# A change to a kernel

A Trainium2 kernel in raw Bass. Each change is traced through the code before it is run; then its result is given, and at the end why.

## The kernel

This version passes the check below. Parts that the changes do not touch are left out, as marked.

~~~python
from contextlib import ExitStack
import concourse.bass as bass
from concourse import mybir
ALU = mybir.AluOpType
ACT = mybir.ActivationFunctionType
AX = mybir.AxisListType
F32 = mybir.dt.float32
F32R = mybir.dt.float32r
F16 = mybir.dt.float16
BF16 = mybir.dt.bfloat16
I32 = mybir.dt.int32
U32 = mybir.dt.uint32
P = 128
# ... lines 14 to 34 left out
def xattn_moe_kernel(nc, x, ctx_in, mask, Wq, bq, Wk, bk, Wv, bv, Wo, bo, w_router, w1, b1, w2, b2, out):
    NB, SQ, D = x.shape
    NK = ctx_in.shape[1]
    NE, _, HID = w1.shape
    NH = 16
    DH = D // NH
    KT = D // P
    MT = HID // P
    NTOK = NB * SQ
    NT = NTOK // P
    TPB = SQ // P
    G = 2
    GT = G * P
    NM = NT // G
# ... lines 49 to 53 left out
    SLOTS = NE * CAP
    KV = NK + 1
    NP = NH // 2
    SR = 3 * DH
    SK = 2 * SR
    MROW = 96
    VW = 3 * DH + 1
    VS = 64
    NG = NH // 2
    PAIRS = 4
    QB = 3
# ... lines 65 to 69 left out
    TOK, GATE, XW = D, D + 1, D + 2
    xe = nc.dram_tensor("expert_in", (SLOTS, XW), F32, kind="Internal").ap()
    xe_v = xe.rearrange("(c t p) d -> p c t d", t=G, p=P)
    qscr = nc.dram_tensor("q_by_head", (QB, D, 3, GT), F32, kind="Internal").ap()
    kscr = nc.dram_tensor("k_by_head", (D, 3, NB * NK), F32, kind="Internal").ap()
    with ExitStack() as es:
# ... lines 76 to 81 left out
        identf = sb("identf", [P, P])
        identb = sb("identb", [P, P], BF16)
        before = sb("before", [P, P], BF16)
# ... lines 85 to 102 left out
        wvT = ft("wvT", [P, KT, D])
# ... lines 104 to 107 left out
        bo3 = ft("bo3", [3, D])
        bo_p = ft("bo_p", [3, 4, D])
        vf = ft("vf", [KV, NB * D])
        vrest = ft("vrest", [KV, 2, NB * D])
# ... lines 112 to 119 left out
        def at_(name, shape, dt=F32):
            return sb_in(ea, name, shape, dt)
        wqT = at_("wqT", [P, KT, D])
        woT = at_("woT", [P, KT, D])
        cT = at_("cT", [P, KT, NB, KV])
        bo_h = at_("bo_h", [3, 3, D], BF16)
# ... lines 126 to 132 left out
        qs = at_("qs", [SK, QB, NP, GT], F32R)
# ... lines 134 to 143 left out
        qh = at_("qh", [P, KT, GT], F32R)
        ql = at_("ql", [P, KT, GT], F32R)
# ... lines 146 to 158 left out
        lg = at_("lg", [P, G, NE])
# ... lines 160 to 163 left out
        ohs = at_("ohs", [P, G, NE], BF16)
        run = at_("run", [P, 2, NE], BF16)
        slotv = at_("slotv", [P, G, NE])
        pick = at_("pick", [P, G, 2, NE])
        sk = at_("sk", [P, G, 2])
# ... lines 169 to 175 stand in the diff
        gt = at_("gt", [P, 2, G, 2])
        ea.close()
# ... lines 178 to 185 left out
        yb = sb("yb", [P, 2, G, D])
        wh = (wh0, wh1)
# ... lines 188 to 194 stand in the diff
            return ps[:, i, :].bitcast(BF16)
        S = {n: sem(n) for n in (
            "const_ready", "const_step", "sel_ready", "zrow_ready", "kst_clear",
# ... lines 198 to 201 left out
            "c_summed", "k_projected", "k_step", "k_split", "k_stored", "kst_loaded", "v_projected", "vf_ready", "vpart_step", "v_split",
            "mask_step", "mask_ready", "bo_step", "bo_ready",
            "stat_step", "rstd_ready", "xn_ready", "xT_ready", "xT_copied", "q_ready", "q_head", "q_rest", "q_stored",
            "qs_loaded0", "qs_loaded1", "qs_loaded2",
            "a_ready", "max_ready", "mhl_step", "mT_ready", "mT_copied",
            "b_ready", "exp_done", "lo_ready", "v32_step", "pv_ready", "norm_step", "o_done", "oT_ready", "oT_copied", "wo_ready",
            "x1_ready", "stat2_step", "rstd2_step", "xn2_ready", "x2T_ready", "x2T_copied", "x1_stored",
            "lg_ready", "lg_copied", "top_ready", "gd_ready", "ge_ready", "tix_ready", "oh_ready", "run_step", "route_step", "run_ready",
            "pos_ready", "slot_ready", "pick_ready", "sk_ready", "gate_step", "gates_ready", "scattered", "zero_done",
            "wraw_loaded0", "wraw_loaded1", "w_head", "w_rest", "xc_loaded0", "xc_loaded1", "fxT_ready", "fxT_head", "fxT_rest",
            "h_ready", "h_relu", "h_head", "h_rest", "y_ready", "y_copied",
            "acc_clear", "tags_ready", "acc_gathered0", "acc_gathered1", "fin_ready", "y_scattered0", "y_scattered1",
        )}
        block = es.enter_context(nc.Block())
        def vpart(i):
            return vcat[:, :, :, i * DH:(i + 1) * DH]
        def vview(t_):
            return t_.rearrange("p (b h d) -> p b h d", b=NB, h=NH)
# ... lines 220 to 224 left out
        def _(sp):
            sp.dma_start(wnat[:, 1], Wk.rearrange("(r p) d -> p r d", p=P)).then_inc(S["wk_loaded"], 16)
            sp.dma_start(cnat[:], ctx_in.rearrange("b k d -> k b d")).then_inc(S["c_loaded"], 16)
            sp.dma_start(wnat[:, 0], Wq.rearrange("(r p) d -> p r d", p=P)).then_inc(S["wq_loaded"], 16)
            sp.dma_start(wnat[:, 2], Wv.rearrange("(r p) d -> p r d", p=P)).then_inc(S["wv_loaded"], 16)
            sp.dma_start(bv_b[:], bv.rearrange("(a d) -> a d", a=1).partition_broadcast(KV)).then_inc(S["bv_loaded"], 16)
            sp.dma_start(wnat[:, 3], Wo.rearrange("(r p) d -> p r d", p=P)).then_inc(S["wo_loaded"], 16)
            sp.dma_start(bo3[:], bo.rearrange("(a d) -> a d", a=1).partition_broadcast(3)).then_inc(S["bo_loaded"], 16)
            sp.dma_start(wr[:], w_router.rearrange("(r p) e -> p r e", p=P)).then_inc(S["wr_loaded"], 16)
# ... lines 234 to 239 stand in the diff
                for b in range(NB):
# ... lines 241 to 258 stand in the diff
                    sp.wait_ge(S["w_rest"], at(2 * e + half - 1))
                if half == 0:
                    sp.dma_start(wraw[:, 0:KT * HID].rearrange("p (k h) -> p k h", k=KT),
                                 w1[at(e)].rearrange("(k p) h -> p k h", p=P)).then_inc(S["wraw_loaded0"], 16)
                else:
                    sp.dma_start(wraw[:, KT * HID:].rearrange("p (k d) -> p k d", k=MT),
                                 w2[at(e)].rearrange("(k p) d -> p k d", p=P)).then_inc(S["wraw_loaded1"], 16)
            def load_chunk(c, par):
                if later(c, 1):
                    sp.wait_ge(S["fxT_ready"], at(c - 1))
                    sp.wait_ge(S["tags_ready"], at(c - 1))
                sp.dma_start(xc[:, par], xe_v[:, at(c)]).then_inc(S["xc_loaded%d" % par], 16)
            def store_x1(i):
# ... lines 272 to 278 stand in the diff
            load_weights(0, 1)
            bounce_q(3)
            sp.dma_start(b2_b[:], b2.rearrange("(a e) d -> a e d", a=1).partition_broadcast(P)).then_inc(S["b2_loaded"], 16)
            bounce_q(4)
            store_x1(0)
            bounce_q(5)
# ... lines 285 to 294 stand in the diff
            def pair(ep, last):
                for a in range(2):
                    e = ep * 2 + a
# ... lines 298 to 309 left out
        def _(pool):
# ... lines 311 to 318 left out
            g.affine_select(out=identb[:], in_=identb[:], compare_op=ALU.not_equal, fill=1.0, base=0,
                            pattern=[[-1, P]], channel_multiplier=1).then_inc(S["const_ready"], 1)
            g.affine_select(out=bscale[:], in_=bscale[:], compare_op=ALU.not_equal, fill=float(NK), base=-NK,
                            pattern=[[0, 1]], channel_multiplier=1).then_inc(S["const_ready"], 1)
            def inverse_std(m_, r_, tag, done, n, per):
                pool.wait_ge(S[tag], 2 * G * (n + 1))
                g.tensor_scalar(r_[:], m_[:, :, 1], EPS, None, ALU.add).then_inc(S[done], 1)
                pool.wait_ge(S[done], per * n + 1)
                g.tensor_tensor(r_[:], r_[:], mhalf[:], ALU.pow).then_inc(S[done], 1)
            def norm1(m):
                inverse_std(mv, rstd, "stat_step", "rstd_ready", m, 2)
                if m < 3:
                    return
                pool.wait_ge(S["rstd_ready"], 2 * (m + 1))
                pool.wait_ge(S["xT_ready"], m)
                g.tensor_tensor(xn[:], xs[:, toks(m), :], mv[:, :, 0:1].to_broadcast([P, G, D]),
                                ALU.subtract).then_inc(S["xn_ready"], 1)
                pool.wait_ge(S["xn_ready"], 2 * m + 1)
                g.tensor_tensor(xn[:], xn[:], rstd[:].unsqueeze(2).to_broadcast([P, G, D]),
                                ALU.mult).then_inc(S["xn_ready"], 1)
# ... lines 339 to 346 stand in the diff
            for part in range(2):
                pool.wait_ge(S["sel_ready"], 2 + part)
                g.affine_select(out=ek_sel[:], in_=ek_sel[:], compare_op=ALU.not_equal, fill=1.0, base=-(MROW + part * NH),
                                pattern=[[-1, NH], [0, KV]], channel_multiplier=1).then_inc(S["sel_ready"], 1)
            pool.wait_ge(S["const_ready"], 3)
            g.tensor_copy(vcat[:, :, :, 3 * DH:VW], bscale[0:KV].unsqueeze(1).unsqueeze(1).to_broadcast([KV, NB, NH, 1])
                          ).then_inc(S["vpart_step"], 1)
# ... lines 354 to 364 left out
            g.iota(iota_e[:], pattern=[[1, NE]], base=0, channel_multiplier=0, allow_small_or_imprecise_dtypes=True)
            g.iota(base_e[:], pattern=[[CAP, NE]], base=0, channel_multiplier=0, allow_small_or_imprecise_dtypes=True)
            g.iota(tokid[:], pattern=[[P, NT], [0, 2]], base=0, channel_multiplier=1,
                   allow_small_or_imprecise_dtypes=True).then_inc(S["const_step"], 1)
# ... lines 369 to 375 stand in the diff
                              vf[:, b * D:(b + 1) * D].rearrange("p (j s d) -> p j s d", s=4, d=DH)[:, :, 2:4, :]
                              ).then_inc(S["v32_step"], 1)
            g.memset(acc[:], 0.0).then_inc(S["acc_clear"], 1)
            def norm2(n):
                inverse_std(mv2, rstd2, "stat2_step", "rstd2_step", n, 4)
                g.tensor_scalar(nmean2[:], mv2[:, :, 0], -1.0, None, ALU.mult).then_inc(S["rstd2_step"], 1)
                pool.wait_ge(S["rstd2_step"], 4 * n + 3)
                g.tensor_tensor(nbias2[:], nmean2[:], rstd2[:], ALU.mult).then_inc(S["rstd2_step"], 1)
            def running(n):
                pool.wait_ge(S["oh_ready"], 2 * (n + 1))
                if n > 0:
                    pool.wait_ge(S["pos_ready"], n)
                g.tensor_tensor(run[:, 0, :], run[:, 1, :], ohs[:, 1, :], ALU.add).then_inc(S["run_step"], 1)
                pool.wait_ge(S["run_step"], 3 * n + 1)
                g.tensor_tensor(ohs[:], oh[:, n % 2, :, 0, :], oh[:, n % 2, :, 1, :], ALU.add).then_inc(S["run_step"], 1)
                pool.wait_ge(S["run_step"], 3 * n + 2)
                g.tensor_tensor(run[:, 1, :], run[:, 0, :], ohs[:, 0, :], ALU.add).then_inc(S["run_ready"], 1)
                if n >= 2:
                    pool.wait_ge(S["route_step"], 4 * (n - 1))
                g.tensor_scalar(eb[:, n % 2], ek[:], float(CAP), None, ALU.mult).then_inc(S["run_step"], 1)
            def picks(n):
                pool.wait_ge(S["slot_ready"], n + 1)
                for t in range(G):
                    g.tensor_tensor(pick[:, t], oh[:, n % 2, t], slotv[:, t, :].unsqueeze(1).to_broadcast([P, 2, NE]),
                                    ALU.mult).then_inc(S["pick_ready"], 1)
            def dispatch(n):
                base = n * 4
                pool.wait_ge(S["sk_ready"], n + 1)
                pool.wait_ge(S["run_step"], 3 * (n + 1))
                g.tensor_tensor(pos[:], sk[:], eb[:, n % 2], ALU.subtract).then_inc(S["route_step"], 1)
                pool.wait_ge(S["route_step"], base + 1)
                g.tensor_scalar(kp[:], pos[:], float(CAP), float(SLOTS), ALU.is_ge, ALU.mult).then_inc(S["route_step"], 1)
                pool.wait_ge(S["gates_ready"], n + 1)
                if n >= 2:
                    pool.wait_ge(S["scattered"], (n - 1) * (2 * G * 16))
                g.tensor_copy(rows[:, n % 2, :, :, TOK], tokid[:, toks(n), :])
                g.tensor_copy(rows[:, n % 2, :, :, GATE], gt[:, n % 2])
# ... lines 413 to 427 stand in the diff
                n = i - 2
                if n >= 0:
                    norm2(n)
                if i + 3 < NM:
                    norm1(i + 3)
                if n >= 0 and i < NM:
# ... lines 434 to 436 left out
                if n == 1:
                    pool.wait_ge(S["zero_done"], 16 * (SLOTS // P // 8))
# ... lines 439 to 451 left out
            def scattered(par, n):
# ... lines 453 to 495 left out
        def _(act):
# ... lines 497 to 519 left out
            def copy_xT(m):
                act.wait_ge(S["xT_ready"], m + 1)
                if m > 0:
                    act.wait_ge(S["q_ready"], m)
                a.activation(xT[:].rearrange("p k t -> p (k t)"), ps[:, XA, :], ACT.Copy).then_inc(S["xT_copied"], 1)
            def head_q(m):
                act.wait_ge(S["q_ready"], m + 1)
                if m > 0:
                    act.wait_ge(S["q_stored"], 48 * m)
                for r in range(KT):
                    ins = a.activation(qh[:, r, :], bank(XB, KT)[:, r, :], ACT.Identity, bias=bcol[:, nb1 + r:nb1 + r + 1])
                ins.then_inc(S["q_head"], 1)
            def exps(m, q):
                u = NG * m + q
                act.wait_ge(S["b_ready"], u + 1)
# ... lines 535 to 545 left out
            def copy_oT(m):
                act.wait_ge(S["oT_ready"], m + 1)
                if m > 0:
                    act.wait_ge(S["wo_ready"], m)
                a.activation(oT[:].rearrange("p k t -> p (k t)"), ps[:, XA, :], ACT.Copy).then_inc(S["oT_copied"], 1)
            def normal2(n):
                act.wait_ge(S["rstd2_step"], 4 * (n + 1))
                if n >= 2:
                    act.wait_ge(S["scattered"], (n - 1) * (2 * G * 16))
                for t in range(G):
                    a.activation(rows[:, n % 2, t, :, 0:D], xs[:, n * G + t, :].unsqueeze(1).to_broadcast([P, 2, D]),
                                 ACT.Identity, bias=nbias2[:, t:t + 1], scale=rstd2[:, t:t + 1]).then_inc(S["xn2_ready"], 1)
            def copy_x2T(n):
                act.wait_ge(S["x2T_ready"], n + 1)
                if n > 0:
                    act.wait_ge(S["lg_ready"], n)
                a.activation(x2T[:].rearrange("p k t -> p (k t)"), ps[:, XA, :], ACT.Copy).then_inc(S["x2T_copied"], 1)
            def copy_mT(m):
                act.wait_ge(S["mT_ready"], m + 1)
                cs = slice((m % MPB) * GT, (m % MPB + 1) * GT)
                a.activation(mmx[MROW:MROW + 2 * NH, cs], bank16(SC)[MROW:MROW + 2 * NH, 0:GT], ACT.Copy).then_inc(S["mT_copied"], 1)
# ... lines 567 to 569 left out
            def head(e, par, half):
                act.wait_ge(S["wraw_loaded%d" % half], at(16 * (e + 1)))
                if later(e, 1):
                    if half == 0:
                        act.wait_ge(S["h_ready"], at((e - 1) * (CPE * MT // 2)))
                    else:
                        act.wait_ge(S["y_ready"], at((e - 1) * CPE))
                hs = slice(half * KT * HID, (half + 1) * KT * HID)
# ... lines 578 to 604 stand in the diff
                    copy_xT(f)
                if i < NM:
                    exps(i, 1)
                    exps(i, 2)
                if 3 <= f < NM:
# ... lines 610 to 617 stand in the diff
                    exps(i, 4)
                    exps(i, 5)
                if n >= 0:
# ... lines 621 to 635 stand in the diff
                    gate_exp(n)
            def ffn_xT(c, par):
                act.wait_ge(S["fxT_ready"], at(c + 1))
                a.activation(xTh[:, par, :], ps[:, 6, :], ACT.Copy).then_inc(S["fxT_head"], 1)
            def ffn_h(e, c, par):
                for i in range(MT // 2):
# ... lines 642 to 652 left out
                    a.activation(hh[:, par, 2 * i * CH:2 * (i + 1) * CH], hf[:, i % 2, :],
                                 ACT.Copy).then_inc(S["h_head"], 1)
# ... lines 655 to 673 left out
        def _(dve):
# ... lines 675 to 688 left out
            def normal1(m):
                dve.wait_ge(S["rstd_ready"], 2 * (m + 1))
                if m > 0:
                    dve.wait_ge(S["xT_ready"], m)
                for t in range(G):
                    v.tensor_scalar(xn[:, t, :], xs[:, m * G + t, :], mv[:, t, 0:1], rstd[:, t:t + 1],
                                    ALU.subtract, ALU.mult).then_inc(S["xn_ready"], 1)
            def rest_q(m):
                dve.wait_ge(S["q_head"], m + 1)
                if m > 0:
                    dve.wait_ge(S["q_stored"], 48 * m)
                for r in range(KT):
                    ins = v.scalar_tensor_tensor(out=ql[:, r, :], in0=bank(XB, KT)[:, r, :],
                                                 scalar=bcol[:, nb1 + r:nb1 + r + 1], in1=qh[:, r, :].bitcast(F32),
                                                 op0=ALU.add, op1=ALU.subtract)
                ins.then_inc(S["q_rest"], 1)
            def maximum(m, p, bank_no=SC):
                dve.wait_ge(S["a_ready"], PAIRS * m + p + 1)
                if m > 0 and p == 0:
                    dve.wait_ge(S["mhl_step"], 2 * m)
                v.tensor_reduce(nm[:, :, 4 * p:4 * p + 4],
                                ps[:, bank_no:bank_no + 2, 0:4 * KV].rearrange("p t (h k) -> p t h k", k=KV), AX.X,
                                ALU.max, negate=True).then_inc(S["max_ready"], 1)
            def split_max(m):
                dve.wait_ge(S["max_ready"], PAIRS * (m + 1))
                if m > 0:
                    dve.wait_ge(S["mT_ready"], m)
                v.tensor_copy(mhl[:, :, 0:NH], nm[:]).then_inc(S["mhl_step"], 1)
                dve.wait_ge(S["mhl_step"], 2 * m + 1)
                v.tensor_tensor(mhl[:, :, NH:2 * NH], nm[:], mhl[:, :, 0:NH], ALU.subtract).then_inc(S["mhl_step"], 1)
# ... lines 719 to 724 left out
            def sum_o(m, t):
                k = 2 * m + t
                dve.wait_ge(S["pv_ready"], k + 1)
                if k > 0:
                    dve.wait_ge(S["o_done"], k)
                pv = ps[:, PV:PV + 2, :].rearrange("p b c -> p (b c)").rearrange("p (h c) -> p h c", h=NH)
                v.tensor_reduce(osum[:], pv[:, :, 0:3 * DH].rearrange("p h (s d) -> p h d s", s=3), AX.X,
                                ALU.add).then_inc(S["norm_step"], 1)
                v.reciprocal(rinv[:], pv[:, :, 3 * DH]).then_inc(S["norm_step"], 1)
            def divide_o(m, t):
# ... lines 735 to 738 left out
                v.tensor_tensor(o[:, t, :].rearrange("p (h d) -> p h d", h=NH), osum[:],
                                rinv[:].unsqueeze(2).to_broadcast([P, NH, DH]), ALU.mult).then_inc(S["o_done"], 1)
            def residual(n):
                dve.wait_ge(S["wo_ready"], n + 1)
                v.tensor_tensor(xs[:, toks(n), :], bank(XB, G), xs[:, toks(n), :], ALU.add).then_inc(S["x1_ready"], 1)
# ... lines 744 to 747 left out
                stats(lambda t: xs[:, n * G + t, :], st2, mv2, "stat2_step", n)
            def slot_values(n):
# ... lines 750 to 756 stand in the diff
                if n > 0:
                    dve.wait_ge(S["route_step"], 4 * n)
# ... lines 759 to 765 stand in the diff
                dve.wait_ge(S["top_ready"], 2 * (n + 1))
                v.tensor_tensor(gd[:], top[:, :, 1], top[:, :, 0], ALU.subtract).then_inc(S["gd_ready"], 1)
                for t in range(G):
                    ins = v.max_index(tix[:, t, :], top[:, t, :], lg[:, t, :])
# ... lines 770 to 775 left out
                if n >= 2:
                    dve.wait_ge(S["pick_ready"], 2 * (n - 1))
# ... lines 778 to 783 left out
                v.tensor_scalar(g1[:], ge[:], 1.0, None, ALU.add).then_inc(S["gate_step"], 1)
# ... lines 785 to 789 left out
                v.tensor_tensor(gt[:, n % 2, :, 1], ge[:], gt[:, n % 2, :, 0], ALU.mult).then_inc(S["gates_ready"], 1)
            def rest(e, par, half):
                hs = slice(half * KT * HID, (half + 1) * KT * HID)
                dve.wait_ge(S["w_head"], at(2 * e + half + 1))
                v.tensor_tensor(wl[par][:, hs], wraw[:, hs], wh[par][:, hs].bitcast(F32),
                                ALU.subtract).then_inc(S["w_rest"], 1)
            def v_rest(i):
                dve.wait_ge(S["vpart_step"], 2 * i + 2)
                whole = vview(vrest[:, 0, :]) if i else vview(vf[:])
                for b in range(NB):
                    ins = v.tensor_tensor(vview(vrest[:, i, :])[:, b], whole[:, b], vpart(i)[:, b], ALU.subtract)
                ins.then_inc(S["vpart_step"], 1)
            stats1(0)
            dve.wait_ge(S["c_copied"], 1)
            v.tensor_reduce(cT[:, :, :, NK:KV], cT[:, :, :, 0:NK], AX.X, ALU.add).then_inc(S["c_summed"], 1)
            normal1(0)
            dve.wait_ge(S["k_projected"], 1)
            dve.wait_ge(S["bias_copied"], 1)
            for r in range(KT):
                ins = v.tensor_scalar(ktf[:, r, :].rearrange("p (b k) -> p b k", b=NB),
                                      ps[:, 3, r * NB * KV:(r + 1) * NB * KV].rearrange("p (b k) -> p b k", b=NB)[:, :, 0:NK],
                                      bcol[:, nb1 + KT + r:nb1 + KT + r + 1], DH ** -0.5, ALU.add, ALU.mult)
            ins.then_inc(S["k_step"], 1)
            dve.wait_ge(S["k_step"], 1)
            v.tensor_copy(kth[:], ktf[:]).then_inc(S["k_split"], 1)
# ... lines 815 to 862 stand in the diff
                if slots and i >= NM:
                    slot_values(n - 1)
                if slots:
                    residual(n)
# ... lines 867 to 884 stand in the diff
                    maximum(i + 1, 2)
                if tail:
                    sum_o(w, 1)
                if nxt:
                    maximum(i + 1, 3)
                    split_max(i + 1)
                if tail:
                    divide_o(w, 1)
                if units:
# ... lines 894 to 913 stand in the diff
                dve.wait_ge(S["fxT_head"], at(c + 1))
                v.tensor_tensor(xTl[:, par, :], ps[:, 6, :], xTh[:, par, :].bitcast(F32),
                                ALU.subtract).then_inc(S["fxT_rest"], 1)
            def ffn_h(c, par):
                for i in range(MT // 2):
                    dve.wait_ge(S["h_head"], at(c * (MT // 2) + i + 1))
                    v.tensor_tensor(hl[:, par, 2 * i * CH:2 * (i + 1) * CH], hf[:, i % 2, :],
                                    hh[:, par, 2 * i * CH:2 * (i + 1) * CH].bitcast(F32),
                                    ALU.subtract).then_inc(S["h_rest"], 1)
            def ffn_y(e, c, par, half):
# ... lines 924 to 926 left out
                v.tensor_tensor(yb[:, par], ps[:, 4 + par, :].rearrange("p (t d) -> p t d", t=G),
                                b2_b[:, at(e), :].unsqueeze(1).to_broadcast([P, G, D]), ALU.add).then_inc(S["y_copied"], 1)
# ... lines 929 to 956 left out
        def _(pe):
            T = nc.tensor
# ... lines 959 to 962 left out
            def turn_weight(w, b, done):
                for k in range(KT):
                    for r in range(KT):
                        ins = T.transpose(ps[:, b, k * D + r * P:k * D + (r + 1) * P],
                                          wnat[:, w, r, k * P:(k + 1) * P], identf[:])
                ins.then_inc(S[done], 1)
# ... lines 969 to 974 left out
            def turn_xn(m):
                pe.wait_ge(S["xn_ready"], 2 * (m + 1))
                if m > 0:
                    pe.wait_ge(S["xT_copied"], m)
                if m >= 4:
                    pe.wait_ge(S["oT_copied"], m - 3)
                turn_macro(lambda t: xn[:, t, :], "xT_ready")
            def project_q(m):
                pe.wait_ge(S["xT_copied"], m + 1)
                if m > 0:
                    pe.wait_ge(S["q_rest"], m)
                if m >= 4:
                    pe.wait_ge(S["x1_ready"], m - 3)
                for r in range(KT):
                    for k in range(KT):
                        ins = T.matmul(bank(XB, KT)[:, r, :], wqT[:, k, r * P:(r + 1) * P], xT[:, k, :],
                                       start=(k == 0), stop=(k == KT - 1))
                ins.then_inc(S["q_ready"], 1)
            def scores(m, p, bank_no=SC, before_=1):
# ... lines 994 to 1004 left out
                for t in range(G):
                    dst = ps[:, bank_no + t, 0:4 * KV]
# ... lines 1007 to 1015 left out
            def turn_max(m):
                pe.wait_ge(S["mhl_step"], 2 * (m + 1))
                for t in range(G):
                    ins = T.transpose(bank16(SC)[MROW:MROW + 2 * NH, t * P:(t + 1) * P], mhl[:, t, :], identb[:])
                ins.then_inc(S["mT_ready"], 1)
            def scores_t(m, q):
# ... lines 1022 to 1027 left out
                for s in range(2):
                    dst = ps[0:KV, ST + q % 2, s * GT:(s + 1) * GT]
# ... lines 1030 to 1032 left out
            def times_v(m, t):
# ... lines 1034 to 1041 left out
                for h in range(NH):
                    q, at0 = h // 2, (h % 2) * GT + t * P
                    dst, j = pv[:, h, 0:VW], q // 2
# ... lines 1045 to 1050 left out
            def turn_o(m):
                pe.wait_ge(S["o_done"], 2 * (m + 1))
                pe.wait_ge(S["xT_copied"], min(m + 4, NM))
                if m > 0:
                    pe.wait_ge(S["x2T_copied"], m)
                turn_macro(lambda t: o[:, t, :], "oT_ready")
            def project_o(m):
                pe.wait_ge(S["oT_copied"], m + 1)
                pe.wait_ge(S["q_rest"], min(m + 4, NM))
                if m > 0:
                    pe.wait_ge(S["x1_ready"], m)
                for t in range(G):
                    ts = slice(t * P, (t + 1) * P)
                    dst = bank(XB, G)[:, t, :]
# ... lines 1065 to 1068 left out
            def turn_x2(n):
                pe.wait_ge(S["xn2_ready"], 2 * (n + 1))
                pe.wait_ge(S["oT_copied"], n + 1)
                pe.wait_ge(S["xT_copied"], min(n + 5, NM))
# ... lines 1073 to 1093 stand in the diff
            pe.wait_ge(S["const_ready"], 1)
            pe.wait_ge(S["wk_loaded"], 16)
            turn_weight(1, 1, "wk_turned")
# ... lines 1097 to 1106 left out
            T.transpose(ps[:, 4, 0:nrow], brow[:], identf[0:nrow, 0:nrow]).then_inc(S["bias_turned"], 1)
# ... lines 1108 to 1114 left out
            turn_xn(0)
            pe.wait_ge(S["wq_copied"], 1)
            project_q(0)
# ... lines 1118 to 1151 stand in the diff
                if units:
                    scores_t(i, 0)
                if front:
# ... lines 1155 to 1168 stand in the diff
                    scores(i + 1, 1)
                if units:
                    scores_t(i, 3)
                if tail:
# ... lines 1173 to 1177 left out
                if nxt:
                    scores(i + 1, 3)
                if units:
                    scores_t(i, 5)
                if slots:
# ... lines 1183 to 1200 stand in the diff
                    project_o(w)
                if slots and i >= NM - 1:
# ... lines 1203 to 1273 left out
~~~

## The check

Each version is built for the chip and then run in the instruction-level simulator with its race detector on. The run must end, and the outputs must be finite and agree with the reference within bounds. A version can fail by a data race, a semaphore race, a deadlock, NaN or inf, wrong values, a read of memory that it has not written, or a refusal by the build. The simulator fills memory that was never written with NaN and refuses most reads of bytes that still belong to an earlier tile.

## Change 1, to the kernel above

~~~diff
--- before.py
+++ after.py
@@ -169,7 +169,7 @@
         eb = at_("eb", [P, 2, G, 2])
         pos = at_("pos", [P, G, 2])
         kp = at_("kp", [P, G, 2])
-        sidx = at_("sidx", [P, G, 2], I32)
+        sidx = at_("sidx", [P, 2, G, 2], I32)
         gd = at_("gd", [P, G])
         ge = at_("ge", [P, G])
         g1 = at_("g1", [P, G])
@@ -188,7 +188,7 @@
         wl = (wl0, wl1)
         ps = es.enter_context(nc.psum_tensor("ps", [P, 8, 512], F32))
         SC, ST, PV, XA, XB = 0, 2, 4, 6, 7
-        LG_AT = 384
+        LG_AT, PO_AT = 384, 448
         def bank(i, k):
             return ps[:, i, :].rearrange("p (a b) -> p a b", a=k)
         def bank16(i):
@@ -234,6 +234,24 @@
             sp.wait_ge(S["k_split"], 2)
             for c, part in enumerate((kth, ktl, kth)):
                 sp.dma_start(kscr[:, c].rearrange("(r p) k -> p r k", p=P), part[:].bitcast(F32)).then_inc(S["k_stored"], 16)
+            def store_q(m):
+                slot = m % QB
+                sp.wait_ge(S["q_rest"], m + 1)
+                if m >= QB:
+                    sp.wait_ge(S["qs_loaded%d" % slot], 16 * (m // QB))
+                for c, part in enumerate((qh, qh, ql)):
+                    sp.dma_start(qscr[slot, :, c].rearrange("(r p) t -> p r t", p=P), part[:].bitcast(F32)).then_inc(S["q_stored"], 16)
+            def load_q(m):
+                slot = m % QB
+                sp.wait_ge(S["q_stored"], 48 * (m + 1))
+                if m >= QB:
+                    sp.wait_ge(S["b_ready"], NG * (m - QB + 1))
+                sp.dma_start(qs[:, slot].bitcast(F32), qscr[slot].rearrange("(j d) c t -> (d c) j t", d=2 * DH)
+                             ).then_inc(S["qs_loaded%d" % slot], 16)
+            def bounce_q(m):
+                store_q(m)
+                load_q(m)
+            store_q(0)
             sp.wait_ge(S["k_stored"], 48)
             sp.wait_ge(S["kst_clear"], 1)
             for par in range(2):
@@ -241,18 +259,7 @@
                     sp.dma_start(kst[par * SR:(par + 1) * SR, b, par::2, 0:NK].bitcast(F32),
                                  kscr.rearrange("(j s d) c (b k) -> s b (d c) j k", s=2, d=DH, b=NB)[par, b]
                                  ).then_inc(S["kst_loaded"], 16)
-            def bounce_q(m):
-                slot = m % QB
-                sp.wait_ge(S["q_rest"], m + 1)
-                if m >= QB:
-                    sp.wait_ge(S["qs_loaded%d" % slot], 16 * (m // QB))
-                for c, part in enumerate((qh, qh, ql)):
-                    sp.dma_start(qscr[slot, :, c].rearrange("(r p) t -> p r t", p=P), part[:].bitcast(F32)).then_inc(S["q_stored"], 16)
-                sp.wait_ge(S["q_stored"], 48 * (m + 1))
-                if m >= QB:
-                    sp.wait_ge(S["b_ready"], NG * (m - QB + 1))
-                sp.dma_start(qs[:, slot].bitcast(F32), qscr[slot].rearrange("(j d) c t -> (d c) j t", d=2 * DH)
-                             ).then_inc(S["qs_loaded%d" % slot], 16)
+            load_q(0)
             def load_weights(e, half):
                 if later(e, 0):
                     sp.wait_ge(S["w_head"], at(2 * e + half - 1))
@@ -272,7 +279,6 @@
                 ts = slice(i * 2 * G, (i + 1) * 2 * G)
                 sp.wait_ge(S["x1_ready"], 2 * (i + 1))
                 sp.dma_start(out_v[:, ts], xs[:, ts]).then_inc(S["x1_stored"], 16)
-            bounce_q(0)
             bounce_q(1)
             bounce_q(2)
             load_weights(0, 0)
@@ -285,10 +291,10 @@
             bounce_q(6)
             store_x1(1)
             bounce_q(7)
+            load_weights(1, 0)
+            load_weights(1, 1)
             store_x1(2)
             store_x1(3)
-            load_weights(1, 0)
-            load_weights(1, 1)
             sp.wait_ge(S["scattered"], 16 * 2 * NT)
             load_chunk(0, 0)
             load_chunk(1, 1)
@@ -339,8 +345,9 @@
             g.memset(kst[:].bitcast(F32).rearrange("p a b c -> p (a b c)"), 0.0).then_inc(S["kst_clear"], 1)
             g.memset(mmx[:], 0.0)
             norm1(0)
+            norm1(1)
+            norm1(2)
             g.memset(ek_sel[:], 0.0).then_inc(S["sel_ready"], 1)
-            norm1(1)
             pool.wait_ge(S["sel_ready"], 1)
             g.affine_select(out=ek_sel[:], in_=ek_sel[:], compare_op=ALU.not_equal, fill=1.0, base=0,
                             pattern=[[0, NH], [-1, KV]], channel_multiplier=1).then_inc(S["sel_ready"], 1)
@@ -369,7 +376,6 @@
             pool.wait_ge(S["const_step"], 2)
             g.affine_select(out=before[:], in_=before[:], compare_op=ALU.is_gt, fill=0.0, base=0,
                             pattern=[[1, P]], channel_multiplier=-1).then_inc(S["const_step"], 1)
-            norm1(2)
             pool.wait_ge(S["vf_ready"], 1)
             for b in range(NB):
                 g.tensor_copy(v32[:, b, :, :, 0:DH],
@@ -413,15 +419,13 @@
                 pool.wait_ge(S["route_step"], base + 2)
                 g.tensor_tensor(kp[:], kp[:], sk[:], ALU.add).then_inc(S["route_step"], 1)
                 pool.wait_ge(S["route_step"], base + 3)
-                if n > 0:
-                    pool.wait_ge(S["scattered"], n * (2 * G * 16))
-                g.tensor_copy(sidx[:], kp[:]).then_inc(S["route_step"], 1)
+                g.tensor_copy(sidx[:, n % 2], kp[:]).then_inc(S["route_step"], 1)
                 pool.wait_ge(S["route_step"], base + 4)
                 pool.wait_ge(S["xn2_ready"], 2 * (n + 1))
                 wait_apart(pool)
                 for t in range(G):
                     for k in range(2):
-                        g.indirect_dma_start(xe, bass.IndirectOffsetOnAxis(ap=sidx[:, t, k:k + 1], axis=0),
+                        g.indirect_dma_start(xe, bass.IndirectOffsetOnAxis(ap=sidx[:, n % 2, t, k:k + 1], axis=0),
                                              rows[:, n % 2, t, k, :], None, bounds_check=SLOTS - 1,
                                              oob_is_err=False).then_inc(S["scattered"], 16)
             for i in range(NM + 2):
@@ -578,27 +582,26 @@
                 a.activation(wh[par][:, hs], wraw[:, hs], ACT.Copy).then_inc(S["w_head"], 1)
             copy_xT(0)
             head_q(0)
+            act.wait_ge(S["wv_turned"], 1)
+            a.activation(wvT[:].rearrange("p k d -> p (k d)"), ps[:, 5, :], ACT.Copy).then_inc(S["wv_copied"], 1)
+            copy_xT(1)
             act.wait_ge(S["mask_turned"], 1)
             a.activation(mmx[0:KV, :], bank16(2)[0:KV, :], ACT.Copy).then_inc(S["mask_copied"], 1)
-            copy_xT(1)
-            act.wait_ge(S["wv_turned"], 1)
-            a.activation(wvT[:].rearrange("p k d -> p (k d)"), ps[:, 5, :], ACT.Copy).then_inc(S["wv_copied"], 1)
             head_q(1)
             act.wait_ge(S["wo_turned"], 1)
-            a.activation(woT[:].rearrange("p k d -> p (k d)"), ps[:, 1, :], ACT.Copy).then_inc(S["wo_copied"], 1)
+            a.activation(woT[:].rearrange("p k d -> p (k d)"), ps[:, 5, :], ACT.Copy).then_inc(S["wo_copied"], 1)
             copy_xT(2)
+            head_q(2)
             act.wait_ge(S["vf_ready"], 1)
             a.activation(vpart(0), vview(vf[:]), ACT.Copy).then_inc(S["vpart_step"], 1)
-            head_q(2)
-            act.wait_ge(S["vpart_step"], 3)
-            a.activation(vpart(1), vview(vrest[:, 0, :]), ACT.Copy).then_inc(S["vpart_step"], 1)
-            act.wait_ge(S["vpart_step"], 5)
-            a.activation(vpart(2), vview(vrest[:, 1, :]), ACT.Copy).then_inc(S["v_split"], 1)
             copy_mT(0)
             for i in range(NM + 2):
                 f, w, n = i + 2, i - 1, i - 2
                 if i < NM:
                     exps(i, 0)
+                if i == 0:
+                    act.wait_ge(S["vpart_step"], 3)
+                    a.activation(vpart(1), vview(vrest[:, 0, :]), ACT.Copy).then_inc(S["vpart_step"], 1)
                 if 1 <= i <= 2:
                     clear_rows(3 * (i - 1))
                 if 3 <= f < NM:
@@ -610,8 +613,13 @@
                     head_q(f)
                 if i < NM:
                     exps(i, 3)
+                if i == 0:
+                    act.wait_ge(S["vpart_step"], 5)
+                    a.activation(vpart(2), vview(vrest[:, 1, :]), ACT.Copy).then_inc(S["v_split"], 1)
                 if 1 <= i <= 2:
                     clear_rows(3 * (i - 1) + 1)
+                if 4 <= i <= 5:
+                    head(0, 0, i - 4)
                 if n >= 0:
                     normal2(n)
                 if i < NM:
@@ -621,15 +629,12 @@
                     copy_x2T(n)
                 if 1 <= i <= 2:
                     clear_rows(3 * (i - 1) + 2)
-                if i == NM:
-                    head(0, 0, 0)
-                    head(0, 0, 1)
                 if i < NM:
                     exps(i, 6)
+                if 0 <= w < NM:
+                    copy_oT(w)
                 if i + 1 < NM:
                     copy_mT(i + 1)
-                if 0 <= w < NM:
-                    copy_oT(w)
                 if i < NM:
                     exps(i, 7)
                 if n >= 0:
@@ -750,7 +755,7 @@
                 dve.wait_ge(S["pos_ready"], n + 1)
                 if n > 0:
                     dve.wait_ge(S["pick_ready"], 2 * n)
-                v.tensor_tensor(slotv[:], ps[:, SC + 1, LG_AT:LG_AT + G * NE].rearrange("p (t e) -> p t e", t=G),
+                v.tensor_tensor(slotv[:], ps[:, SC + 1, PO_AT:PO_AT + G * NE].rearrange("p (t e) -> p t e", t=G),
                                 base_e[:].unsqueeze(1).to_broadcast([P, G, NE]), ALU.add).then_inc(S["slot_ready"], 1)
             def picked(n):
                 dve.wait_ge(S["pick_ready"], 2 * (n + 1))
@@ -759,7 +764,7 @@
                 v.tensor_reduce(sk[:], pick[:], AX.X, ALU.add).then_inc(S["sk_ready"], 1)
             def route(n):
                 dve.wait_ge(S["lg_ready"], n + 1)
-                v.tensor_copy(lg[:], ps[:, SC, LG_AT:LG_AT + G * NE].rearrange("p (t e) -> p t e", t=G)).then_inc(S["lg_copied"], 1)
+                v.tensor_copy(lg[:], ps[:, SC + 1, LG_AT:LG_AT + G * NE].rearrange("p (t e) -> p t e", t=G)).then_inc(S["lg_copied"], 1)
                 dve.wait_ge(S["lg_copied"], n + 1)
                 for t in range(G):
                     v.max(top[:, t, :], lg[:, t, :]).then_inc(S["top_ready"], 1)
@@ -815,48 +820,47 @@
             dve.wait_ge(S["k_split"], 1)
             v.tensor_tensor(ktl[:], ktf[:], kth[:].bitcast(F32), ALU.subtract).then_inc(S["k_split"], 1)
             stats1(1)
-            rest_q(0)
-            normal1(1)
             dve.wait_ge(S["mask_loaded"], 16)
             v.tensor_scalar(mb[:, :, 0:NK], mraw[:], 0.0, NEG, ALU.is_equal, ALU.mult).then_inc(S["mask_step"], 1)
+            normal1(1)
             dve.wait_ge(S["mask_step"], 1)
             v.tensor_reduce(mrow[:], mb[:, :, 0:NK], AX.X, ALU.max).then_inc(S["mask_step"], 1)
+            rest_q(0)
             dve.wait_ge(S["mask_step"], 2)
             v.tensor_scalar(mb[:, :, NK], mrow[:], -1.0, NEG, ALU.is_ge, ALU.mult).then_inc(S["mask_ready"], 1)
             stats1(2)
+            normal1(2)
             rest_q(1)
-            normal1(2)
+            maximum(0, 0, SC)
+            maximum(0, 1, ST)
             dve.wait_ge(S["v_projected"], 1)
             dve.wait_ge(S["bv_loaded"], 16)
             dve.wait_ge(S["const_ready"], 3)
             for b in range(NB):
                 ins = v.scalar_tensor_tensor(out=vf[:, b * D:(b + 1) * D], in0=bv_b[:], scalar=bscale[0:KV],
-                                             in1=ps[0:KV, 0, b * D:(b + 1) * D], op0=ALU.mult, op1=ALU.add)
+                                             in1=ps[0:KV, 4, b * D:(b + 1) * D], op0=ALU.mult, op1=ALU.add)
             ins.then_inc(S["vf_ready"], 1)
+            maximum(0, 2, SC)
+            maximum(0, 3, ST)
+            split_max(0)
+            rest_q(2)
             v_rest(0)
-            rest_q(2)
             dve.wait_ge(S["bo_loaded"], 16)
             v.tensor_copy(bo_h[:, 0, :], bo3[:]).then_inc(S["bo_step"], 1)
-            maximum(0, 0, SC)
-            dve.wait_ge(S["bo_step"], 1)
-            v.tensor_tensor(bo_p[:, 0, :], bo3[:], bo_h[:, 0, :], ALU.subtract).then_inc(S["bo_step"], 1)
-            maximum(0, 1, ST)
-            v_rest(1)
-            maximum(0, 2, SC)
-            dve.wait_ge(S["bo_step"], 2)
-            v.tensor_copy(bo_h[:, 1, :], bo_p[:, 0, :]).then_inc(S["bo_step"], 1)
-            maximum(0, 3, ST)
-            split_max(0)
-            dve.wait_ge(S["bo_step"], 3)
-            v.tensor_tensor(bo_p[:, 1, :], bo_p[:, 0, :], bo_h[:, 1, :], ALU.subtract).then_inc(S["bo_step"], 1)
-            dve.wait_ge(S["const_ready"], 3)
-            v.tensor_scalar(bo_p[:, 2, :], bo_h[:, 0, :], identf[0:3, 0:1], None, ALU.mult).then_inc(S["bo_step"], 1)
-            dve.wait_ge(S["bo_step"], 5)
-            v.scalar_tensor_tensor(out=bo_p[:, 3, :], in0=bo_h[:, 1, :], scalar=identf[0:3, 1:2], in1=bo_p[:, 2, :],
-                                   op0=ALU.mult, op1=ALU.add).then_inc(S["bo_step"], 1)
-            dve.wait_ge(S["bo_step"], 6)
-            v.scalar_tensor_tensor(out=bo_h[:, 2, :], in0=bo_p[:, 1, :], scalar=identf[0:3, 2:3], in1=bo_p[:, 3, :],
-                                   op0=ALU.mult, op1=ALU.add).then_inc(S["bo_ready"], 1)
+            def rest_bo():
+                dve.wait_ge(S["bo_step"], 1)
+                v.tensor_tensor(bo_p[:, 0, :], bo3[:], bo_h[:, 0, :], ALU.subtract).then_inc(S["bo_step"], 1)
+                dve.wait_ge(S["bo_step"], 2)
+                v.tensor_copy(bo_h[:, 1, :], bo_p[:, 0, :]).then_inc(S["bo_step"], 1)
+                dve.wait_ge(S["bo_step"], 3)
+                v.tensor_tensor(bo_p[:, 1, :], bo_p[:, 0, :], bo_h[:, 1, :], ALU.subtract).then_inc(S["bo_step"], 1)
+                v.tensor_scalar(bo_p[:, 2, :], bo_h[:, 0, :], identf[0:3, 0:1], None, ALU.mult).then_inc(S["bo_step"], 1)
+                dve.wait_ge(S["bo_step"], 5)
+                v.scalar_tensor_tensor(out=bo_p[:, 3, :], in0=bo_h[:, 1, :], scalar=identf[0:3, 1:2], in1=bo_p[:, 2, :],
+                                       op0=ALU.mult, op1=ALU.add).then_inc(S["bo_step"], 1)
+                dve.wait_ge(S["bo_step"], 6)
+                v.scalar_tensor_tensor(out=bo_h[:, 2, :], in0=bo_p[:, 1, :], scalar=identf[0:3, 2:3], in1=bo_p[:, 3, :],
+                                       op0=ALU.mult, op1=ALU.add).then_inc(S["bo_ready"], 1)
             for i in range(NM + 2):
                 f, w, n = i + 2, i - 1, i - 2
                 units, nxt, front, tail, slots = i < NM, i + 1 < NM, 3 <= f < NM, 0 <= w < NM, n >= 0
@@ -867,18 +871,20 @@
                     stats2(n)
                 if units:
                     rest_p(i, 0)
+                if tail:
+                    sum_o(w, 0)
                 if nxt:
                     maximum(i + 1, 0)
-                if tail:
-                    sum_o(w, 0)
+                if front:
+                    rest_q(f)
                 if nxt:
                     maximum(i + 1, 1)
                 if tail:
                     divide_o(w, 0)
-                if front:
-                    rest_q(f)
                 if units:
                     rest_p(i, 1)
+                if i == 0:
+                    v_rest(1)
                 if slots and i >= NM:
                     picked(n - 1)
                 if nxt:
@@ -894,20 +900,20 @@
                     rest_p(i, 2)
                 if i + 3 < NM:
                     stats1(i + 3)
-                if i == NM:
-                    rest(0, 0, 0)
                 if units:
                     rest_p(i, 3)
+                if i == 0:
+                    rest_bo()
                 if slots:
                     route(n)
                     if n >= 1 and i < NM:
                         slot_values(n - 1)
-                if i == NM + 1:
-                    rest(0, 0, 1)
                 if slots:
                     if n >= 1 and i < NM:
                         picked(n - 1)
                     gates(n)
+                if 4 <= i <= 5:
+                    rest(0, 0, i - 4)
             slot_values(NM - 1)
             picked(NM - 1)
             def ffn_xT(c, par):
@@ -1073,21 +1079,23 @@
                 turn_macro(lambda t: rows[:, n % 2, t, 0, :], "x2T_ready")
             def logits(n):
                 pe.wait_ge(S["x2T_copied"], n + 1)
-                pe.wait_ge(S["mT_copied"], min(n + 4, NM))
                 if n > 0:
                     pe.wait_ge(S["lg_copied"], n)
+                if n >= NM - 2:
+                    pe.wait_ge(S["slot_ready"], n)
                 for t in range(G):
                     for k in range(KT):
-                        ins = T.matmul(ps[:, SC, LG_AT + t * NE:LG_AT + (t + 1) * NE],
+                        ins = T.matmul(ps[:, SC + 1, LG_AT + t * NE:LG_AT + (t + 1) * NE],
                                        x2T[:, k, t * P:(t + 1) * P], wr[:, k, :],
                                        start=(k == 0), stop=(k == KT - 1))
                 ins.then_inc(S["lg_ready"], 1)
             def positions(n):
                 pe.wait_ge(S["run_ready"], n + 1)
+                pe.wait_ge(S["lg_copied"], n + 1)
                 if n > 0:
                     pe.wait_ge(S["slot_ready"], n)
                 for t in range(G):
-                    dst = ps[:, SC + 1, LG_AT + t * NE:LG_AT + (t + 1) * NE]
+                    dst = ps[:, SC + 1, PO_AT + t * NE:PO_AT + (t + 1) * NE]
                     T.matmul(dst, before[:], ohs[:, t, :], start=True, stop=False)
                     ins = T.matmul(dst, onesb[:], run[:, t, :], start=False, stop=True)
                 ins.then_inc(S["pos_ready"], 1)
@@ -1118,34 +1126,32 @@
             pe.wait_ge(S["wv_loaded"], 16)
             turn_weight(2, 5, "wv_turned")
             turn_xn(1)
-            pe.wait_ge(S["bias_copied"], 1)
             pe.wait_ge(S["mask_ready"], 1)
             pe.wait_ge(S["const_ready"], 2)
             for t in range(TPB):
                 ins = T.transpose(bank16(2)[0:KV, t * P:(t + 1) * P], mb[:, t, :], identb[:])
             ins.then_inc(S["mask_turned"], 1)
             project_q(1)
+            turn_xn(2)
+            pe.wait_ge(S["kst_loaded"], 16 * 4)
+            pe.wait_ge(S["mask_copied"], 1)
+            scores(0, 0, SC, 2)
+            scores(0, 1, ST, 2)
+            pe.wait_ge(S["bias_copied"], 1)
             pe.wait_ge(S["wv_copied"], 1)
             for b in range(NB):
                 for k in range(KT):
-                    ins = T.matmul(ps[0:KV, 0, b * D:(b + 1) * D], cT[:, k, b, :], wvT[:, k, :],
+                    ins = T.matmul(ps[0:KV, 4, b * D:(b + 1) * D], cT[:, k, b, :], wvT[:, k, :],
                                    start=(k == 0), stop=(k == KT - 1))
             ins.then_inc(S["v_projected"], 1)
+            scores(0, 2, SC, 2)
+            scores(0, 3, ST, 2)
             pe.wait_ge(S["wo_loaded"], 16)
-            turn_weight(3, 1, "wo_turned")
-            turn_xn(2)
+            turn_weight(3, 5, "wo_turned")
+            turn_max(0)
             project_q(2)
-            pe.wait_ge(S["kst_loaded"], 16 * 4)
-            pe.wait_ge(S["vf_ready"], 1)
-            pe.wait_ge(S["wo_copied"], 1)
-            pe.wait_ge(S["mask_copied"], 1)
-            for p in range(PAIRS):
-                scores(0, p, (SC, ST)[p % 2], 2)
-            turn_max(0)
             pe.wait_ge(S["sel_ready"], 4)
             pe.wait_ge(S["mask_copied"], 1)
-            pe.wait_ge(S["v_split"], 1)
-            pe.wait_ge(S["vpart_step"], 5)
             for i in range(NM + 2):
                 f, w, n = i + 2, i - 1, i - 2
                 units, nxt, front, tail, slots = i < NM, i + 1 < NM, 3 <= f < NM, 0 <= w < NM, n >= 0
@@ -1155,14 +1161,16 @@
                     turn_xn(f)
                 if i == 1:
                     pe.wait_ge(S["v32_step"], 2 + NB)
+                    pe.wait_ge(S["v_split"], 1)
+                    pe.wait_ge(S["vpart_step"], 5)
                 if tail:
                     times_v(w, 0)
                 if units:
                     scores_t(i, 1)
+                if front:
+                    project_q(f)
                 if nxt:
                     scores(i + 1, 0)
-                if front:
-                    project_q(f)
                 if units:
                     scores_t(i, 2)
                 if nxt:
@@ -1183,18 +1191,19 @@
                     turn_x2(n)
                 if units:
                     scores_t(i, 6)
+                if tail:
+                    turn_o(w)
                 if nxt:
                     turn_max(i + 1)
-                if tail:
-                    turn_o(w)
                 if i == 0:
                     pe.wait_ge(S["wr_loaded"], 16)
                     pe.wait_ge(S["bo_ready"], 1)
                     pe.wait_ge(S["const_step"], 3)
+                    pe.wait_ge(S["wo_copied"], 1)
                 if slots:
-                    logits(n)
                     if n >= 1 and i < NM:
                         positions(n - 1)
+                    logits(n)
                 if units:
                     scores_t(i, 7)
                 if tail:
~~~

### Trace

1. Hunks in order.
- `sidx` gains a slot axis; +16 bytes per partition.
- `PO_AT = 448` is new.
- SP: `bounce_q` is split into `store_q`/`load_q`, with `store_q(0)` before the `kst` loads. `load_weights(1, *)` moves ahead of `store_x1(2)`.
- Pool: `norm1(1)` and `norm1(2)` move earlier.
- `dispatch`: the wait `scattered >= n * (2 * G * 16)` is removed; `sidx[:, n % 2]` is used.
- ACT setup is reordered: `woT` is read from bank 5; `vpart(1)` and `vpart(2)` move into trip 0; `head(0,0,*)` moves to trips 4 and 5; `copy_oT` precedes `copy_mT`.
- DVE: positions are read at `PO_AT` and logits in bank SC+1; setup is reordered, with vf from bank 4; `rest_bo`; `rest_q` earlier; `rest(0,0,*)` in trips 4 and 5.
- PE: logits and positions share bank 1 with new waits; V projection goes to bank 4, Wo to bank 5; `turn_o` precedes `turn_max`; `positions` precedes `logits`.

2. Sizes. `store_x1(0..3)` waits `x1_ready` up to 8, so NM = 8 and each dispatch adds 2·G·16 = 64 to `scattered`. Logits occupy columns 384 onward and positions 448 onward. The bank ends at 512, so both fit if G·NE ≤ 64; NE is not printed.

3. Bank 1: can PE write it while DVE reads it? The Trainium skill's PSUM page makes bank × quadrant the unit of collision, so distinct columns do not help.
- Middle trip i=5, n=3: `turn_max(6)` waits `mhl_step`, so the maxima of macro 6 are done. `positions(2)` waits `lg_copied >= 3` and `slot_ready >= 2`, so earlier reads are done. `logits(3)` follows on PE. DVE runs `route(3)` after `lg_ready >= 4`, then `slot_values(2)`. Every read follows both writes.
- Tail i=8, n=6: `slot_values(5)` runs at the trip's start, and `logits(6)` waits `slot_ready >= 6`, which is that read. Trip 9 waits 7.
- `positions` waits `lg_copied >= n + 1`, so it follows its own route.
- Accumulation groups on PE run one after another, so no `start=True` clears an open group.
The waits at the head of `scores` are left out.

4. Does losing `mT_copied` in `logits` expose bank 0? Logits no longer write bank 0. The next writer is `scores`; the waits in it and in `scores_t` are unprinted. Nothing printed fails.

5. Setup banks. The V projection writes bank 4 after `bias_copied`, which covers the bias transpose there. Wo writes bank 5 after `wv_copied`. `times_v` uses banks 4 and 5 from trip 1, after `wo_copied` (trip 0) and `v_split`, which ACT reaches only after `vf_ready`. Scores on banks 2 and 3 follow `mask_copied` and `kst_loaded`, the latter behind `k_split` and so behind the DVE read of bank 3. Closed.

6. Setup deadlock?
- ACT waits `wo_turned` before `copy_xT(2)`. PE reaches the Wo turn after `scores(0,3)`, needing from ACT only work up to `head_q(1)`, plus `wv_copied`. `turn_xn(2)` needs `xT_copied >= 2`. `project_q(2)` needs `xT_copied >= 3` and comes after the Wo turn.
- Pool's `norm1(2)` needs `stats1(2)`, which DVE reaches after `rest_q(0)` and the mask, needing no later Pool work in print.
- `vpart_step`: Pool 1, ACT 2, `v_rest(0)` 3, ACT in trip 0 4, `v_rest(1)` 5, then `v_split`. `v_rest(1)` follows `rest_p(0,1)`, and ACT's wait for 5 follows `exps(0,3)`. No cycle appears.
- `bo_step` counts 1 to 6 with the same waits; the dropped `const_ready` wait was already met by the vf step.

7. Loop order. `project_q(f)` waits `x1_ready >= f-3`, the residual at the head of the same DVE trip. `rest_q(f)` needs `head_q(f)` after `exps(i,2)`; its `scores_t(i,2)` needs nothing behind `rest_q(f)`. `turn_o(w)` needs `divide_o(w,1)`, which does not wait for `turn_max(i+1)`. `copy_oT` before `copy_mT` matches PE's order.

8. Early weights. `head(0,0,0)` in trip 4 waits `wraw_loaded0 >= 16`. `load_weights(1,0)` waits `w_rest >= 1` and the next waits 2, given in trips 4 and 5. The placement of `wh0` and `wl0` is left out, so overlap with attention buffers cannot be judged.

9. `scattered`. Does the removed wait guard more than `sidx`? The old `dispatch(n)` waited for n·64 before issuing, so one dispatch at most was in flight. The remaining wait is `(n - 1) * (2 * G * 16)`. If dispatches n-2 and n-1 are both in flight, that count can be reached by a mixture. The DMA page states that DMAs on one queue are not ordered, and that a shared semaphore can fill early from a later DMA.

10. Does another chain restore the order? For trips i < 8, `dispatch(n-1)` needs `sk_ready >= n`, from `picked(n-1)`, after `slot_values(n-1)`, after `route(n)`, which needs `logits(n)` and so `normal2(n)`. ACT's `normal2(n)` waits `scattered >= (n-1)*64`, exactly what the deleted wait in `dispatch(n-1)` asked. So `dispatch(1)` follows a wait of 64 and `dispatch(4)`, in trip 7, follows `normal2(5)`'s wait of 256. The middle of the loop is safe, correcting step 9 for those trips.

11. Tail. In trip 8, `if slots and i >= NM: slot_values(n - 1)` runs before `route(6)`, and `picked(5)` follows it. Neither needs `normal2(6)`. `dispatch(5)` then waits `sk_ready >= 6`, `gates_ready >= 6`, `scattered >= 256` and `xn2_ready >= 12`; the last is `normal2(5)`. Nothing printed makes it wait for `dispatch(4)`, whose increments run from 256 to 320. Dispatches 4 and 5 can both be in flight. `normal2(6)` waits 320 before rewriting `rows` slot 0, which `dispatch(4)` reads; that 320 can come partly from `dispatch(5)`. `dispatch(6)` waits 320 before writing `rows` and `sidx` slot 0, with the same ambiguity. The body of `wait_apart(pool)` and Pool's tail code are left out, so a wait there could still close this.

12. Weighing. Banks, counts and setup order close in print. The open fault is the single `scattered` semaphore shared by two dispatches in the last trips: a wait that different increments can meet, with a possible data race on `rows` behind it. Other slot-reused loads carry one semaphore per slot (`qs_loaded0..2`, `xc_loaded0/1`), which this one lacks. The forecast is a semaphore race.

Verdict before the run: it fails with a semaphore race (chance of passing: 35 in 100).

### Result

The version failed with a semaphore race.

~~~text
SemaphoreRace: Pool (I-675) increments semaphore 197:scattered from 320 to 336 and is not ordered after Activation (I-1592)'s wait for it >= 320, which can be met by Pool (I-637) (incremented it to 272), Pool (I-640) (incremented it to 288), Pool (I-643) (incremented it to 304), Pool (I-646) (incremented it to 320) and also by Pool (I-640) (incremented it to 288), Pool (I-643) (incremented it to 304), Pool (I-646) (incremented it to 320) and this update: on hardware the wait may pass after either.
~~~

## Trying a fix

Step 11 found it: I-675 is `dispatch(5)`'s first scatter, I-637 to I-646 are `dispatch(4)`'s, and I-1592 is `normal2(6)`'s wait for 320. Waiting for n·64 just before the scatters orders every counted increment, while the slotted `sidx` copy stays ahead of that wait.

~~~diff
--- before.py
+++ after.py
@@ -422,4 +422,6 @@
                 g.tensor_copy(sidx[:, n % 2], kp[:]).then_inc(S["route_step"], 1)
                 pool.wait_ge(S["route_step"], base + 4)
+                if n > 0:
+                    pool.wait_ge(S["scattered"], n * (2 * G * 16))
                 pool.wait_ge(S["xn2_ready"], 2 * (n + 1))
                 wait_apart(pool)
~~~

The scatters of `dispatch(n)` now follow all n·64 earlier increments, so the waits in `normal2`, `dispatch` and SP are unambiguous. The new wait needs only scatters already issued by Pool, so it adds no cycle, and no space or semaphore is added. The main risk is a fault the first one hid, such as the early `head(0, 0, ...)` and `rest(0, 0, ...)` writes into weight buffers whose placement is left out. Chance of passing: 82 in 100.

The patched version passed the check.

The pass confirms that ordering each dispatch's scatters after the n·64 earlier increments clears the fault; the patched version was not run on a chip. The cure is real but orders more than needed: it restores the deleted wait, later in `dispatch`, and gives up two dispatches in flight in the tail. The `sidx` copy still runs ahead. The same wait also covers `normal2(7)` and `dispatch(7)`, which wait for 384, so no further place needs mending.

## Why change 1 failed

The rule: an increment that a wait for at least a count did not count is safe when it is ordered after that wait, or after the increments that the wait counted. The message shows both orders missing: I-675's update is not ordered after the wait, and it can stand in for I-637's counted increment. Before the change, `pool.wait_ge(S["scattered"], n * (2 * G * 16))` gave the second order in every trip, the tail included.

A chip can be harmed (not run): the Trainium skill's DMA page says that a shared semaphore can fill from the later DMA's early engines, so `normal2(6)` could overwrite `rows` slot 0 while `dispatch(4)` still reads it.

The trace in hindsight. The forecast was right. Step 11 decided it, by finding the order missing in the tail, and step 10 rightly confined the fault there by showing the chain through `normal2(n)`.

The result settles the doubt over `wait_apart(pool)` and the left-out Pool code: neither orders the reported increment after that wait. Step 11's second ambiguous wait, in `dispatch(6)`, is not named by the message; the patched version orders it too. The `rows` race stays not run. Steps 2, 3, 4 and 8 left points open on unprinted lines; the patched version's pass leaves no simulator fault there.

To carry over. When a change gives a buffer a second slot and drops the wait that kept one DMA batch in flight, check every remaining wait on the shared semaphore, the drain trips separately: an order that the steady loop supplies through another engine may be missing there.
